# A change to a kernel

A Trainium2 kernel in Tile. Each change is traced through the code before it is run; then its result is given, and at the end why.

## The kernel

This version passes the check below.

~~~python
from contextlib import ExitStack
import concourse.bass as bass
import concourse.tile as tile
from concourse import mybir
from concourse.masks import make_identity
from concourse._compat import with_exitstack
F32 = mybir.dt.float32
AF = mybir.ActivationFunctionType
ALU = mybir.AluOpType
AX = mybir.AxisListType
PSUM = bass.MemoryType.PSUM
EPS = 1e-5
MAX_REL = 16
MASKED = -1e30
ORDER = (7, 1, 6, 0, 5, 3, 4, 2)
@with_exitstack
def tile_attn_ffn_block(
    ctx: ExitStack,
    tc: tile.TileContext,
    x: bass.AP,
    Wq: bass.AP,
    Wk: bass.AP,
    Wv: bass.AP,
    Wp: bass.AP,
    bp: bass.AP,
    rel_table: bass.AP,
    W_r: bass.AP,
    W_k: bass.AP,
    W_v: bass.AP,
    mu_r: bass.AP,
    mu_k: bass.AP,
    out: bass.AP,
):
    nc = tc.nc
    B, T, C = x.shape
    H, _, D = Wq.shape
    P = 128
    NT = T // P
    NC = C // P
    NPAIR = H // 2
    NCP = NT // 2
    CT = 2 * P
    HB = 512
    BW = P + MAX_REL
    WL = P - 1 + BW
    QD = 32
    NQ = P // QD
    QSCALE = D**-0.5
    assert (NT, NC) == (8, 2)
    const = ctx.enter_context(tc.tile_pool(name="const", bufs=1))
    ctx.enter_context(tc.manual_schedule())
    ident = const.tile([P, P], F32, name="ident")
    make_identity(nc, ident)
    wp_sb = const.tile([P, NPAIR, C], F32, name="wp_sb")
    wrT = const.tile([P, NC, C], F32, name="wrT")
    wkT = const.tile([P, NC, C], F32, name="wkT")
    wvT = const.tile([P, NC, C], F32, name="wvT")
    bp_bc = const.tile([P, C], F32, name="bp_bc")
    mu = const.tile([P, 2, NC], F32, name="mu")
    onem = const.tile([P, 2, NC], F32, name="onem")
    bm = const.tile([P, H, BW], F32, name="bm")
    mhalf = const.tile([P, 2], F32, name="mhalf")
    nc.gpsimd.memset(mhalf, -0.5)
    dram = ctx.enter_context(tc.tile_pool(name="dram", bufs=1, space=bass.MemoryType.DRAM))
    ps_l = ctx.enter_context(tc.tile_pool(name="ps_l", bufs=1, space=PSUM))
    ps_h = ctx.enter_context(tc.tile_pool(name="ps_h", bufs=1, space=PSUM))
    ps_m = ctx.enter_context(tc.tile_pool(name="ps_m", bufs=2, space=PSUM))
    small = ctx.enter_context(tc.tile_pool(name="small", bufs=4))
    ins = ctx.enter_context(tc.tile_pool(name="ins", bufs=2))
    acts = ctx.enter_context(tc.tile_pool(name="acts", bufs=2))
    def pm_tile(name):
        return ps_m.tile([P, HB], F32, tag="pm", name=name)
    def load_rows(b, c, what):
        t = ins.tile(
            [P, 2, C], F32, tag=what, name=f"{what}_{b}_{c}", bufs=2 if what == "xin" else 1
        )
        nc.sync.dma_start(
            t, x[b, c * CT : (c + 1) * CT, :].rearrange("(n p) c -> p n c", p=P)
        )
        return t
    def load_weights(pr):
        res = []
        for name, w in (("wq", Wq), ("wk", Wk)):
            t = ins.tile([P, NC, P], F32, tag=name, name=f"{name}_{pr}")
            for cc in range(NC):
                nc.sync.dma_start(
                    t[:, cc, :].rearrange("p (h d) -> p h d", d=D),
                    w[2 * pr : 2 * pr + 2, cc * P : (cc + 1) * P, :].rearrange("h p d -> p h d"),
                )
            res.append(t)
        t = ins.tile([P, 2, NC, D], F32, tag="wv", name=f"wv_{pr}")
        nc.sync.dma_start(
            t.rearrange("p h c d -> p (h c) d"),
            Wv[2 * pr : 2 * pr + 2].rearrange("h (c p) d -> p (h c) d", p=P),
        )
        res.append(t)
        return res
    def norm_stats(src, what):
        st = small.tile([P, 2, 6], F32, tag="st", name=f"st_{what}")
        mv = small.tile([P, 2, 2], F32, tag="mv", name=f"mv_{what}")
        for i in range(2):
            nc.vector.bn_stats(st[:, i, :], src[:, i, :])
            nc.vector.bn_aggr(mv[:, i, :], st[:, i, :])
        ve = small.tile([P, 2], F32, tag="ve", name=f"ve_{what}")
        nc.vector.tensor_scalar(ve, mv[:, :, 1], EPS, None, ALU.add)
        rs = small.tile([P, 2], F32, tag="rs", name=f"rs_{what}")
        nc.gpsimd.tensor_tensor(rs, ve, mhalf, ALU.pow)
        nb = small.tile([P, 2], F32, tag="nb", name=f"nb_{what}")
        nc.vector.scalar_tensor_tensor(nb, mv[:, :, 0], -1.0, rs, ALU.mult, ALU.mult)
        return rs, nb
    def normed(dst, src, rn):
        rs, nb = rn
        for i in range(2):
            nc.gpsimd.tensor_scalar(
                dst[:, i, :], src[:, i, :], rs[:, i : i + 1], nb[:, i : i + 1], ALU.mult, ALU.add
            )
    def turned(dst, src, what):
        pm = pm_tile(f"pm_t_{what}")
        pmv = pm.rearrange("p (c t) -> p c t", c=NC)
        for k in range(2):
            for cc in range(NC):
                nc.tensor.transpose(
                    pmv[:, cc, k * P : (k + 1) * P], src[:, k, cc * P : (cc + 1) * P], ident
                )
        nc.scalar.copy(dst, pmv)
    first_rows = [load_rows(0, c, "xin") for c in range(2)]
    first_w = load_weights(0)
    with tc.tile_pool(name="prep", bufs=1) as prep:
        tab = prep.tile([P, MAX_REL + 1, H], F32, name="tab")
        nc.scalar.dma_start(
            tab.rearrange("p k h -> p (k h)"),
            rel_table[0 : MAX_REL + 1, :].rearrange("k h -> (k h)").partition_broadcast(P),
        )
        raws = []
        for src in (W_r, W_k, W_v):
            raw = prep.tile([P, NC, C], F32, tag="raw", name="raw", bufs=3)
            nc.scalar.dma_start(raw, src.rearrange("(k p) c -> p k c", p=P))
            raws.append(raw)
        nc.scalar.dma_start(bp_bc, bp.partition_broadcast(P))
        for i, m in enumerate((mu_r, mu_k)):
            nc.scalar.dma_start(mu[:, i, :], m.rearrange("(k p) -> p k", p=P))
        line = prep.tile([P, H, WL], F32, name="line")
        nc.gpsimd.memset(line[:, :, 0:P], 0.0)
        nc.gpsimd.memset(line[:, :, P + MAX_REL : WL], MASKED)
        nc.vector.tensor_tensor(
            line[:, :, P : P + MAX_REL],
            tab[:, 1 : MAX_REL + 1, :].rearrange("p k h -> p h k"),
            tab[:, 0:1, :].rearrange("p k h -> p h k").to_broadcast([P, H, MAX_REL]),
            ALU.subtract,
        )
        skew = dram.tile([P, H * WL], F32, name="skew")
        nc.sync.dma_start(skew, line.rearrange("p h w -> p (h w)"))
        moved = bass.AP(
            tensor=skew.tensor,
            offset=skew.offset + P - 1,
            ap=[[H * WL - 1, P], [WL, H], [1, BW]],
        )
        nc.sync.dma_start(bm, moved)
        nc.vector.tensor_scalar(onem, mu, -1.0, 1.0, ALU.mult, ALU.add)
        for raw, dst, scale in zip(raws, (wrT, wkT, wvT), (1.0, 1.0, 0.5)):
            pm = pm_tile("pm_w")
            pmv = pm.rearrange("p (c t) -> p c t", c=NC)
            for cc in range(NC):
                for dd in range(NC):
                    nc.tensor.transpose(
                        pmv[:, cc, dd * P : (dd + 1) * P], raw[:, dd, cc * P : (cc + 1) * P], ident
                    )
            nc.scalar.mul(dst, pmv, scale)
    nc.sync.dma_start(wp_sb, Wp.rearrange("(k p) c -> p k c", p=P))
    turnp = ctx.enter_context(tc.tile_pool(name="turnp", bufs=1))
    turn_l = turnp.tile([P, NT, NQ, 2, 2, QD], F32, name="turn_l")
    nc.vector.memset(turn_l[:, NT - 1, :, 0, :, :], 0.0)
    def stages_in(b, halves):
        for c in range(NCP):
            box = {}
            def s0(c=c, box=box):
                box["x"] = first_rows[c] if b == 0 and c < 2 else load_rows(b, c, "xin")
            def s1(c=c, box=box):
                box["rn"] = norm_stats(box["x"], f"in_{b}_{c}")
            def s2(c=c, box=box):
                xn = acts.tile([P, 2, C], F32, tag="xn", name=f"xn_in_{b}_{c}")
                normed(xn, box["x"], box["rn"])
                box["xn"] = xn
            def s3(c=c, box=box):
                if c % 2 == 0:
                    halves.append(
                        acts.tile([P, NC, HB], F32, tag=f"xnT{c // 2}", name=f"xnT_{b}_{c // 2}")
                    )
                o = (c % 2) * CT
                turned(halves[c // 2][:, :, o : o + CT], box["xn"], f"in_{b}_{c}")
            yield from (s0, s1, s2, s3)
    def stages_out(b, c, oT, ys):
        box = {}
        def s0():
            box["x"] = load_rows(b, c, "xre")
            box["ao"] = acts.tile([P, 2, C], F32, tag="ao", name=f"ao_{b}_{c}")
        def mm(k):
            def go():
                pm = pm_tile(f"pm_p_{b}_{c}_{k}")
                for pr in range(NPAIR):
                    nc.tensor.matmul(
                        pm[:, :C],
                        oT[pr, c][:, k * P : (k + 1) * P],
                        wp_sb[:, pr, :],
                        start=(pr == 0),
                        stop=(pr == NPAIR - 1),
                    )
                nc.vector.tensor_tensor(box["ao"][:, k, :], pm[:, :C], bp_bc, ALU.add)
            return go
        def s3():
            box["rn"] = norm_stats(box["ao"], f"ao_{b}_{c}")
        def s4():
            y = acts.tile([P, 2, C], F32, tag=f"y{c}", name=f"y_{b}_{c}", bufs=1)
            normed(y, box["ao"], box["rn"])
            nc.gpsimd.tensor_tensor(y, y, box["x"], ALU.add)
            ys[c] = y
        return [s0, mm(0), mm(1), s3, s4]
    def stages_ffn(b, c, ys, carry):
        box = {}
        def s0():
            box["rn"] = norm_stats(ys[c], f"y_{b}_{c}")
        def s1():
            box["yn"] = acts.tile([P, 2, C], F32, tag="xn", name=f"yn_{b}_{c}")
            normed(box["yn"], ys[c], box["rn"])
        def s2():
            ynT = acts.tile([P, NC, CT + 1], F32, tag="ynT", name=f"ynT_{b}_{c}", bufs=1)
            if c == 0:
                nc.gpsimd.memset(ynT[:, :, 0], 0.0)
            else:
                nc.gpsimd.tensor_copy(ynT[:, :, 0], carry[0])
            turned(ynT[:, :, 1 : CT + 1], box["yn"], f"y_{b}_{c}")
            if c + 1 < NCP:
                carry[:] = [small.tile([P, NC], F32, tag="carry", name=f"carry_{b}_{c}")]
                nc.gpsimd.tensor_copy(carry[0], ynT[:, :, CT])
            box["ynT"] = ynT
        def mix(w, name):
            def go():
                ynT = box["ynT"]
                t = acts.tile([P, NC, CT], F32, tag=name, name=f"{name}_{b}_{c}", bufs=1)
                for cc in range(NC):
                    nc.scalar.mul(t[:, cc, :], ynT[:, cc, 0:CT], onem[:, w, cc : cc + 1])
                    nc.vector.scalar_tensor_tensor(
                        t[:, cc, :],
                        ynT[:, cc, 1 : CT + 1],
                        mu[:, w, cc : cc + 1],
                        t[:, cc, :],
                        ALU.mult,
                        ALU.add,
                    )
                box[name] = t
            return go
        def keys():
            pm = pm_tile(f"pm_k_{b}_{c}")
            pmv = pm.rearrange("p (k f) -> p k f", k=2)
            for dd in range(NC):
                for cc in range(NC):
                    nc.tensor.matmul(
                        pmv[:, dd, :],
                        wkT[:, cc, dd * P : (dd + 1) * P],
                        box["xk"][:, cc, :],
                        start=(cc == 0),
                        stop=(cc == NC - 1),
                    )
            ka = acts.tile([P, NC, CT], F32, tag="ka", name=f"ka_{b}_{c}", bufs=1)
            nc.scalar.activation(ka, pmv, AF.Relu)
            nc.gpsimd.tensor_tensor(ka, ka, ka, ALU.mult)
            box["ka"] = ka
        def second(lhs, w, what):
            pm = pm_tile(f"pm_{what}_{b}_{c}")
            pmv = pm.rearrange("p (k f) -> p k f", k=2)
            for kk in range(2):
                for cc in range(NC):
                    nc.tensor.matmul(
                        pmv[:, kk, :],
                        lhs[:, cc, kk * P : (kk + 1) * P],
                        w[:, cc, :],
                        start=(cc == 0),
                        stop=(cc == NC - 1),
                    )
            return pmv
        def gate():
            r = acts.tile([P, 2, C], F32, tag="r", name=f"r_{b}_{c}", bufs=1)
            nc.scalar.activation(r, second(box["xr"], wrT, "r"), AF.Tanh, scale=0.5)
            box["r"] = r
        def values():
            f = acts.tile([P, 2, C], F32, tag="ao", name=f"f_{b}_{c}")
            nc.vector.scalar_tensor_tensor(
                f, box["r"], 1.0, second(box["ka"], wvT, "v"), ALU.add, ALU.mult
            )
            box["f"] = f
        def s8():
            box["rn2"] = norm_stats(box["f"], f"f_{b}_{c}")
        def s9():
            f = box["f"]
            normed(f, f, box["rn2"])
            nc.gpsimd.tensor_tensor(f, f, ys[c], ALU.add)
            nc.sync.dma_start(
                out[b, c * CT : (c + 1) * CT, :].rearrange("(n p) c -> p n c", p=P), f
            )
        return [s0, s1, s2, mix(1, "xk"), mix(0, "xr"), keys, gate, values, s8, s9]
    def project(b, pr, name, w, g, half, dst, scale):
        pm = pm_tile(f"pm_{name}_{b}_{pr}_{g}")
        for cc in range(NC):
            nc.tensor.matmul(
                pm, w[:, cc, :], half[:, cc, :], start=(cc == 0), stop=(cc == NC - 1)
            )
        nc.scalar.mul(dst[:, g * HB : (g + 1) * HB], pm, scale)
    def project_v(b, pr, w, g, half, v):
        pm = pm_tile(f"pm_v_{b}_{pr}_{g}")
        pmv = pm.rearrange("p (k f) -> p k f", f=P)
        for k in range(NT // 2):
            for cc in range(NC):
                nc.tensor.matmul(
                    pmv[:, k, :],
                    half[:, cc, k * P : (k + 1) * P],
                    w[:, :, cc, :],
                    start=(cc == 0),
                    stop=(cc == NC - 1),
                )
        nc.scalar.copy(v[:, g * NT // 2 : (g + 1) * NT // 2, :], pmv)
    def scores(st, tb):
        n = (tb + 1) * P
        pool, size, tag = (ps_l, T, "sl") if n > HB else (ps_h, HB, "sh")
        s = pool.tile([P, 2, size], F32, tag=tag, name=f"s_{st['what']}_{tb}")
        for c0 in range(0, n, HB):
            c1 = min(n, c0 + HB)
            for hh in range(2):
                rows = slice(hh * D, (hh + 1) * D)
                nc.tensor.matmul(
                    s[:, hh, c0:c1],
                    st["q"][rows, tb * P : (tb + 1) * P],
                    st["k"][rows, c0:c1],
                    start=True,
                    stop=True,
                )
        return s
    def attend(st, k, o):
        pm = pm_tile(f"pm_o_{st['what']}_{k}")
        d = st["d"][k]
        long = 2 * k + 2 > NT // 2
        for jt in range(2 * k + 2):
            for hh in range(2):
                rows = slice(hh * D, (hh + 1) * D)
                if not long:
                    t0 = 0 if jt <= 2 * k else 1
                    dst = pm[rows, t0 * P : CT].rearrange("p (t j) -> p t j", j=P)
                    src = d[:, jt, t0:2, hh, :]
                elif jt <= 2 * k:
                    dst = pm[rows, :CT].rearrange("p (g j) -> p g j", j=QD)
                    src = d[:, jt, :, :, hh, :].rearrange("p q t j -> p (q t) j")
                else:
                    dst = pm[rows, :CT].rearrange("p (q t j) -> p q t j", t=2, j=QD)[:, :, 1, :]
                    src = d[:, jt, :, 1, hh, :]
                nc.tensor.matmul(
                    dst,
                    st["v"][:, jt, rows],
                    src,
                    start=(jt == 0),
                    stop=(jt == 2 * k + 1),
                )
        if long:
            nc.scalar.copy(
                o.rearrange("p (t q j) -> p t q j", t=2, j=QD),
                pm[:, :CT].rearrange("p (q t j) -> p t q j", t=2, j=QD),
            )
        else:
            nc.scalar.copy(o, pm[:, :CT])
    units = [(b, pr) for b in range(B) for pr in range(NPAIR)]
    NU = len(units)
    xnT = {b: [] for b in range(B)}
    oT = {b: {} for b in range(B)}
    ys = {b: {} for b in range(B)}
    state = {}
    weights = {0: first_w}
    def unit(u):
        if u not in state:
            b, pr = units[u]
            state[u] = {
                "what": f"{b}_{pr}",
                "q": acts.tile([P, T], F32, tag="q", name=f"q_{b}_{pr}"),
                "k": acts.tile([P, T], F32, tag="k", name=f"k_{b}_{pr}"),
                "v": acts.tile([P, NT, P], F32, tag="v", name=f"v_{b}_{pr}"),
                "d": {},
            }
        return state[u]
    def do_qk(u, name, g):
        if u < NU:
            b, pr = units[u]
            i, scale = {"q": (0, QSCALE), "k": (1, 1.0)}[name]
            project(b, pr, name, weights[u][i], g, xnT[b][g], unit(u)[name], scale)
    def do_v(u, g):
        b, pr = units[u]
        project_v(b, pr, weights[u][2], g, xnT[b][g], unit(u)["v"])
    def do_av(u, k):
        if u >= 0:
            b, pr = units[u]
            o = acts.tile([P, CT], F32, tag=f"oT{k}", name=f"oT_{b}_{pr}_{k}", bufs=NPAIR + 1)
            attend(state[u], k, o)
            oT[b][pr, k] = o
    def soft_a(u, tb, s):
        n = (tb + 1) * P
        w = min(n, BW)
        pr = units[u][1]
        nc.vector.tensor_tensor(
            s[:, :, n - w : n], s[:, :, n - w : n], bm[:, 2 * pr : 2 * pr + 2, BW - w :], ALU.add
        )
        nmax = small.tile([P, 2], F32, tag="nmax", name=f"nmax_{u}_{tb}")
        nc.vector.tensor_reduce(nmax, s[:, :, :n], AX.X, ALU.max, negate=True)
        tot = small.tile([P, 2], F32, tag="tot", name=f"tot_{u}_{tb}")
        return {"u": u, "tb": tb, "s": s, "nmax": nmax, "tot": tot, "p": []}
    def soft_exp(z, hh):
        n = (z["tb"] + 1) * P
        size, tag = (T, "pl") if n > HB else (HB, "ph")
        p = acts.tile([P, size], F32, tag=tag, name=f"p_{z['u']}_{z['tb']}_{hh}", bufs=3)
        nc.scalar.activation(
            p[:, :n],
            z["s"][:, hh, :n],
            AF.Exp,
            bias=z["nmax"][:, hh : hh + 1],
            scale=1.0,
            accum_out=z["tot"][:, hh : hh + 1],
        )
        z["p"].append(p)
    def soft_scale(z):
        n = (z["tb"] + 1) * P
        rcp = small.tile([P, 2], F32, tag="rcp", name=f"rcp_{z['u']}_{z['tb']}")
        nc.vector.reciprocal(rcp, z["tot"])
        for hh in range(2):
            p = z["p"][hh]
            nc.gpsimd.tensor_scalar(
                p[:, :n], p[:, :n], rcp[:, hh : hh + 1], 1.0, ALU.mult, ALU.mult
            )
    def turn_long(z, hh):
        tb = z["tb"]
        n = (tb + 1) * P
        nc.vector.transpose(
            turn_l[:, : tb + 1, :, tb % 2, hh, :].rearrange("p a r j -> p (a r) j"),
            z["p"][hh][:, :n].rearrange("p (a j) -> p a j", j=QD),
        )
    def shuffle(u, k):
        nj = 2 * k + 2
        d = turnp.tile([P, NT, NQ, 2, 2, QD], F32, tag="dl", name=f"d_{u}_{k}")
        for r in range(NQ):
            for q in range(NQ):
                nc.sync.dma_start(
                    d[r * QD : (r + 1) * QD, :nj, q, :, :, :].rearrange("p a t h j -> p a (t h j)"),
                    turn_l[q * QD : (q + 1) * QD, :nj, r, :, :, :].rearrange(
                        "p a t h j -> p a (t h j)"
                    ),
                )
        state[u]["d"][k] = d
    def turn_short(z):
        tb, u = z["tb"], z["u"]
        k, m = tb // 2, tb + 1
        if tb % 2:
            state[u]["d"][k] = turnp.tile(
                [P, NT // 2, 2, 2, P], F32, tag="dh", name=f"d_{u}_{k}"
            )
        d = state[u]["d"][k]
        both = 2 * m * P <= HB
        for hh in range(2):
            if hh == 0 or not both:
                pm = pm_tile(f"pm_x_{u}_{tb}_{hh}")
                pmv = pm.rearrange("p (a j) -> p a j", j=P)
            o = hh * m if both else 0
            for j in range(m):
                nc.tensor.transpose(pmv[:, o + j, :], z["p"][hh][:, j * P : (j + 1) * P], ident)
            if not both:
                nc.scalar.copy(d[:, :m, tb % 2, hh, :], pmv[:, :m, :])
        if both:
            nc.scalar.copy(
                d[:, :m, tb % 2, :, :], pmv[:, : 2 * m, :].rearrange("p (h a) j -> p a h j", h=2)
            )
    steps = [(u, tb) for u in range(NU) for tb in ORDER]
    def run_all(stages):
        for s in stages:
            s()
    run_all(stages_in(0, xnT[0]))
    for name in "kq":
        for g in range(2):
            do_qk(0, name, g)
    out_q, ffn_q, in_q, carry = [], [], [], []
    started = [False] * B
    live = {}
    live[0] = scores(unit(0), ORDER[0])
    soft = {}
    for i in range(len(steps) + 2):
        u, it = divmod(i, NT)
        b = min(u, NU - 1) // NPAIR
        pr = u % NPAIR
        if i + 1 < len(steps):
            nu, ntb = steps[i + 1]
            live[i + 1] = scores(unit(nu), ntb)
        fill = []
        if it == 0 and u < NU:
            fill = [lambda: do_v(u, 0)]
            if u + 1 < NU:
                weights[u + 1] = load_weights(units[u + 1][1])
            if pr == 0 and b + 1 < B:
                in_q = list(stages_in(b + 1, xnT[b + 1]))
        elif it == 1 and u < NU:
            fill = [lambda: do_v(u, 1)]
        elif it == 2:
            fill = [lambda: do_av(u - 1, 2)]
        elif it == 3:
            fill = [lambda: do_av(u - 1, 1)]
        elif it == 4:
            fill = [lambda: do_qk(u + 1, "k", 0), lambda: do_qk(u + 1, "q", 1)]
        elif it == 5:
            fill = [lambda: do_qk(u + 1, "k", 1)]
        elif it == 6:
            fill = [lambda: do_av(u, 3), lambda: do_qk(u + 1, "q", 0)]
        elif it == 7:
            fill = [lambda: do_av(u, 0)]
        if fill:
            fill[0]()
        if i < len(steps):
            soft[i] = soft_a(*steps[i], live.pop(i))
            soft_exp(soft[i], 0)
        for f in fill[1:]:
            f()
        if i < len(steps):
            soft_exp(soft[i], 1)
        if 0 <= i - 1 < len(steps):
            soft_scale(soft[i - 1])
        if i - 2 >= 0:
            z = soft.pop(i - 2)
            if z["tb"] >= NT // 2:
                for hh in range(2):
                    turn_long(z, hh)
                if z["tb"] % 2 == 0:
                    shuffle(z["u"], z["tb"] // 2)
            else:
                turn_short(z)
        done = None
        if it in (6, 7) and pr == NPAIR - 1 and u < NU:
            done = (b, 3 if it == 6 else 0)
        elif it in (2, 3) and pr == 0 and u > 0 and u < NU:
            done = (b - 1, 2 if it == 2 else 1)
        if ffn_q and it != 6:
            ffn_q.pop(0)()
        if out_q:
            out_q.pop(0)()
            if 0 in ys[turn_of] and not ffn_q and not started[turn_of]:
                started[turn_of] = True
                for c in range(NCP):
                    ffn_q += stages_ffn(turn_of, c, ys[turn_of], carry)
        if done:
            turn_of = done[0]
            out_q += stages_out(*done, oT[done[0]], ys[done[0]])
        if in_q and it % 2 == 1:
            in_q.pop(0)()
        if u < NU and it == 3 and pr == NPAIR - 1:
            run_all(in_q)
            in_q = []
    run_all(out_q)
    b = B - 1
    for k in (2, 1):
        do_av(NU - 1, k)
    for k in (2, 1):
        run_all(stages_out(b, k, oT[b], ys[b]))
    for c in [] if started[b] else range(NCP):
        run_all(stages_ffn(b, c, ys[b], carry))
    run_all(ffn_q)
_INS = [
    "L0_attn_x",
    "L0_attn_Wq",
    "L0_attn_Wk",
    "L0_attn_Wv",
    "L0_attn_Wp",
    "L0_attn_bp",
    "L0_attn_rel_table",
    "L0_ffn_W_r",
    "L0_ffn_W_k",
    "L0_ffn_W_v",
    "L0_ffn_mu_r",
    "L0_ffn_mu_k",
]
_OUTS = [((8, 1024, 256), "float32")]
def kernel(**inputs):
    import numpy as _np
    import concourse.bacc as _bacc
    import concourse.tile as _tile
    from concourse import mybir as _mybir
    from concourse.bass_utils import run_bass_kernel_spmd as _run
    nc = _bacc.Bacc("TRN2", target_bir_lowering=False, num_devices=1)
    arrays, args = {}, []
    for name in _INS:
        a = _np.ascontiguousarray(inputs[name])
        arrays[f"in_{name}_dram"] = a
        args.append(nc.dram_tensor(f"in_{name}_dram", a.shape, _mybir.dt.from_np(a.dtype), kind="ExternalInput").ap())
    for i, (shape, dtype) in enumerate(_OUTS):
        dt = _mybir.dt.from_np(_np.dtype(dtype))
        args.append(nc.dram_tensor(f"out_{i}_dram", shape, dt, kind="ExternalOutput").ap())
    with _tile.TileContext(nc) as tc:
        tile_attn_ffn_block(tc, *args)
    r = _run(nc, [arrays], core_ids=[0])
    got = tuple(r.results[0][f"out_{i}_dram"] for i in range(len(_OUTS)))
    return got[0]
~~~

## The check

Each version is built for the chip and then run in the instruction-level simulator with its race detector on. The run must end, and the outputs must be finite and agree with the reference within bounds. A version can fail by a data race, a semaphore race, a deadlock, NaN or inf, wrong values, a read of memory that it has not written, or a refusal by the build. The simulator fills memory that was never written with NaN and refuses most reads of bytes that still belong to an earlier tile. Tile gives a tile its slot at its first write; tiles of one tag take their slots in the order in which the code first writes them, while other ready work may be reordered; a deadlock over slots is found when the kernel is built.

## Change 1, to the kernel above

~~~diff
--- before.py
+++ after.py
@@ -78,38 +78,42 @@
             t, x[b, c * CT : (c + 1) * CT, :].rearrange("(n p) c -> p n c", p=P)
         )
         return t
-    def load_weights(pr):
+    def load_wqk(pr):
         res = []
         for name, w in (("wq", Wq), ("wk", Wk)):
-            t = ins.tile([P, NC, P], F32, tag=name, name=f"{name}_{pr}")
+            t = ins.tile([P, NC, P], F32, tag=name, name=f"{name}_{pr}", bufs=1)
             for cc in range(NC):
                 nc.sync.dma_start(
                     t[:, cc, :].rearrange("p (h d) -> p h d", d=D),
                     w[2 * pr : 2 * pr + 2, cc * P : (cc + 1) * P, :].rearrange("h p d -> p h d"),
                 )
             res.append(t)
-        t = ins.tile([P, 2, NC, D], F32, tag="wv", name=f"wv_{pr}")
+        return res
+    def load_wv(pr):
+        t = ins.tile([P, 2, NC, D], F32, tag="wv", name=f"wv_{pr}", bufs=1)
         nc.sync.dma_start(
             t.rearrange("p h c d -> p (h c) d"),
             Wv[2 * pr : 2 * pr + 2].rearrange("h (c p) d -> p (h c) d", p=P),
         )
-        res.append(t)
-        return res
+        return [t]
     def norm_stats(src, what):
         st = small.tile([P, 2, 6], F32, tag="st", name=f"st_{what}")
         mv = small.tile([P, 2, 2], F32, tag="mv", name=f"mv_{what}")
         for i in range(2):
             nc.vector.bn_stats(st[:, i, :], src[:, i, :])
+        for i in range(2):
             nc.vector.bn_aggr(mv[:, i, :], st[:, i, :])
         ve = small.tile([P, 2], F32, tag="ve", name=f"ve_{what}")
         nc.vector.tensor_scalar(ve, mv[:, :, 1], EPS, None, ALU.add)
+        nm = small.tile([P, 2], F32, tag="nm", name=f"nm_{what}")
+        nc.vector.tensor_scalar(nm, mv[:, :, 0], -1.0, None, ALU.mult)
+        return ve, nm
+    def normed(dst, src, rn, what):
+        ve, nm = rn
         rs = small.tile([P, 2], F32, tag="rs", name=f"rs_{what}")
         nc.gpsimd.tensor_tensor(rs, ve, mhalf, ALU.pow)
         nb = small.tile([P, 2], F32, tag="nb", name=f"nb_{what}")
-        nc.vector.scalar_tensor_tensor(nb, mv[:, :, 0], -1.0, rs, ALU.mult, ALU.mult)
-        return rs, nb
-    def normed(dst, src, rn):
-        rs, nb = rn
+        nc.gpsimd.tensor_tensor(nb, nm, rs, ALU.mult)
         for i in range(2):
             nc.gpsimd.tensor_scalar(
                 dst[:, i, :], src[:, i, :], rs[:, i : i + 1], nb[:, i : i + 1], ALU.mult, ALU.add
@@ -123,105 +127,60 @@
                     pmv[:, cc, k * P : (k + 1) * P], src[:, k, cc * P : (cc + 1) * P], ident
                 )
         nc.scalar.copy(dst, pmv)
-    first_rows = [load_rows(0, c, "xin") for c in range(2)]
-    first_w = load_weights(0)
-    with tc.tile_pool(name="prep", bufs=1) as prep:
-        tab = prep.tile([P, MAX_REL + 1, H], F32, name="tab")
-        nc.scalar.dma_start(
-            tab.rearrange("p k h -> p (k h)"),
-            rel_table[0 : MAX_REL + 1, :].rearrange("k h -> (k h)").partition_broadcast(P),
-        )
-        raws = []
-        for src in (W_r, W_k, W_v):
-            raw = prep.tile([P, NC, C], F32, tag="raw", name="raw", bufs=3)
-            nc.scalar.dma_start(raw, src.rearrange("(k p) c -> p k c", p=P))
-            raws.append(raw)
-        nc.scalar.dma_start(bp_bc, bp.partition_broadcast(P))
-        for i, m in enumerate((mu_r, mu_k)):
-            nc.scalar.dma_start(mu[:, i, :], m.rearrange("(k p) -> p k", p=P))
-        line = prep.tile([P, H, WL], F32, name="line")
-        nc.gpsimd.memset(line[:, :, 0:P], 0.0)
-        nc.gpsimd.memset(line[:, :, P + MAX_REL : WL], MASKED)
-        nc.vector.tensor_tensor(
-            line[:, :, P : P + MAX_REL],
-            tab[:, 1 : MAX_REL + 1, :].rearrange("p k h -> p h k"),
-            tab[:, 0:1, :].rearrange("p k h -> p h k").to_broadcast([P, H, MAX_REL]),
-            ALU.subtract,
-        )
-        skew = dram.tile([P, H * WL], F32, name="skew")
-        nc.sync.dma_start(skew, line.rearrange("p h w -> p (h w)"))
-        moved = bass.AP(
-            tensor=skew.tensor,
-            offset=skew.offset + P - 1,
-            ap=[[H * WL - 1, P], [WL, H], [1, BW]],
-        )
-        nc.sync.dma_start(bm, moved)
-        nc.vector.tensor_scalar(onem, mu, -1.0, 1.0, ALU.mult, ALU.add)
-        for raw, dst, scale in zip(raws, (wrT, wkT, wvT), (1.0, 1.0, 0.5)):
-            pm = pm_tile("pm_w")
-            pmv = pm.rearrange("p (c t) -> p c t", c=NC)
-            for cc in range(NC):
-                for dd in range(NC):
-                    nc.tensor.transpose(
-                        pmv[:, cc, dd * P : (dd + 1) * P], raw[:, dd, cc * P : (cc + 1) * P], ident
-                    )
-            nc.scalar.mul(dst, pmv, scale)
-    nc.sync.dma_start(wp_sb, Wp.rearrange("(k p) c -> p k c", p=P))
-    turnp = ctx.enter_context(tc.tile_pool(name="turnp", bufs=1))
-    turn_l = turnp.tile([P, NT, NQ, 2, 2, QD], F32, name="turn_l")
-    nc.vector.memset(turn_l[:, NT - 1, :, 0, :, :], 0.0)
-    def stages_in(b, halves):
-        for c in range(NCP):
-            box = {}
-            def s0(c=c, box=box):
-                box["x"] = first_rows[c] if b == 0 and c < 2 else load_rows(b, c, "xin")
-            def s1(c=c, box=box):
-                box["rn"] = norm_stats(box["x"], f"in_{b}_{c}")
-            def s2(c=c, box=box):
-                xn = acts.tile([P, 2, C], F32, tag="xn", name=f"xn_in_{b}_{c}")
-                normed(xn, box["x"], box["rn"])
-                box["xn"] = xn
-            def s3(c=c, box=box):
-                if c % 2 == 0:
-                    halves.append(
-                        acts.tile([P, NC, HB], F32, tag=f"xnT{c // 2}", name=f"xnT_{b}_{c // 2}")
-                    )
-                o = (c % 2) * CT
-                turned(halves[c // 2][:, :, o : o + CT], box["xn"], f"in_{b}_{c}")
-            yield from (s0, s1, s2, s3)
+    def stages_in(b, c, halves):
+        box = {}
+        def s0():
+            box["x"] = load_rows(b, c, "xin")
+        def s1():
+            box["rn"] = norm_stats(box["x"], f"in_{b}_{c}")
+        def s2():
+            box["xn"] = acts.tile([P, 2, C], F32, tag="xn", name=f"xn_in_{b}_{c}")
+            normed(box["xn"], box["x"], box["rn"], f"in_{b}_{c}")
+        def s3():
+            if c % 2 == 0:
+                halves.append(
+                    acts.tile([P, NC, HB], F32, tag=f"xnT{c // 2}", name=f"xnT_{b}_{c // 2}")
+                )
+            o = (c % 2) * CT
+            turned(halves[c // 2][:, :, o : o + CT], box["xn"], f"in_{b}_{c}")
+        return [s0, s1, s2, s3]
     def stages_out(b, c, oT, ys):
         box = {}
+        def mm(k):
+            box["pm"] = pm_tile(f"pm_p_{b}_{c}_{k}")
+            for pr in range(NPAIR):
+                nc.tensor.matmul(
+                    box["pm"][:, :C],
+                    oT[pr, c][:, k * P : (k + 1) * P],
+                    wp_sb[:, pr, :],
+                    start=(pr == 0),
+                    stop=(pr == NPAIR - 1),
+                )
+        def bias(k):
+            nc.vector.tensor_tensor(box["ao"][:, k, :], box["pm"][:, :C], bp_bc, ALU.add)
         def s0():
             box["x"] = load_rows(b, c, "xre")
             box["ao"] = acts.tile([P, 2, C], F32, tag="ao", name=f"ao_{b}_{c}")
-        def mm(k):
-            def go():
-                pm = pm_tile(f"pm_p_{b}_{c}_{k}")
-                for pr in range(NPAIR):
-                    nc.tensor.matmul(
-                        pm[:, :C],
-                        oT[pr, c][:, k * P : (k + 1) * P],
-                        wp_sb[:, pr, :],
-                        start=(pr == 0),
-                        stop=(pr == NPAIR - 1),
-                    )
-                nc.vector.tensor_tensor(box["ao"][:, k, :], pm[:, :C], bp_bc, ALU.add)
-            return go
+            mm(0)
+        def s1():
+            bias(0)
+            mm(1)
+        def s2():
+            bias(1)
+            box["rn"] = norm_stats(box["ao"], f"ao_{b}_{c}")
         def s3():
-            box["rn"] = norm_stats(box["ao"], f"ao_{b}_{c}")
-        def s4():
             y = acts.tile([P, 2, C], F32, tag=f"y{c}", name=f"y_{b}_{c}", bufs=1)
-            normed(y, box["ao"], box["rn"])
+            normed(y, box["ao"], box["rn"], f"ao_{b}_{c}")
             nc.gpsimd.tensor_tensor(y, y, box["x"], ALU.add)
             ys[c] = y
-        return [s0, mm(0), mm(1), s3, s4]
+        return [s0, s1, s2, s3]
     def stages_ffn(b, c, ys, carry):
         box = {}
         def s0():
             box["rn"] = norm_stats(ys[c], f"y_{b}_{c}")
         def s1():
             box["yn"] = acts.tile([P, 2, C], F32, tag="xn", name=f"yn_{b}_{c}")
-            normed(box["yn"], ys[c], box["rn"])
+            normed(box["yn"], ys[c], box["rn"], f"y_{b}_{c}")
         def s2():
             ynT = acts.tile([P, NC, CT + 1], F32, tag="ynT", name=f"ynT_{b}_{c}", bufs=1)
             if c == 0:
@@ -229,27 +188,29 @@
             else:
                 nc.gpsimd.tensor_copy(ynT[:, :, 0], carry[0])
             turned(ynT[:, :, 1 : CT + 1], box["yn"], f"y_{b}_{c}")
+            box["ynT"] = ynT
+        def s3():
+            ynT = box["ynT"]
             if c + 1 < NCP:
                 carry[:] = [small.tile([P, NC], F32, tag="carry", name=f"carry_{b}_{c}")]
                 nc.gpsimd.tensor_copy(carry[0], ynT[:, :, CT])
-            box["ynT"] = ynT
-        def mix(w, name):
-            def go():
-                ynT = box["ynT"]
+            for w, name in ((1, "xk"), (0, "xr")):
                 t = acts.tile([P, NC, CT], F32, tag=name, name=f"{name}_{b}_{c}", bufs=1)
                 for cc in range(NC):
                     nc.scalar.mul(t[:, cc, :], ynT[:, cc, 0:CT], onem[:, w, cc : cc + 1])
+                box[name] = t
+        def s4():
+            for w, name in ((1, "xk"), (0, "xr")):
+                for cc in range(NC):
                     nc.vector.scalar_tensor_tensor(
-                        t[:, cc, :],
-                        ynT[:, cc, 1 : CT + 1],
+                        box[name][:, cc, :],
+                        box["ynT"][:, cc, 1 : CT + 1],
                         mu[:, w, cc : cc + 1],
-                        t[:, cc, :],
+                        box[name][:, cc, :],
                         ALU.mult,
                         ALU.add,
                     )
-                box[name] = t
-            return go
-        def keys():
+        def s5():
             pm = pm_tile(f"pm_k_{b}_{c}")
             pmv = pm.rearrange("p (k f) -> p k f", k=2)
             for dd in range(NC):
@@ -261,10 +222,8 @@
                         start=(cc == 0),
                         stop=(cc == NC - 1),
                     )
-            ka = acts.tile([P, NC, CT], F32, tag="ka", name=f"ka_{b}_{c}", bufs=1)
-            nc.scalar.activation(ka, pmv, AF.Relu)
-            nc.gpsimd.tensor_tensor(ka, ka, ka, ALU.mult)
-            box["ka"] = ka
+            box["ka"] = acts.tile([P, NC, CT], F32, tag="ka", name=f"ka_{b}_{c}", bufs=1)
+            nc.scalar.activation(box["ka"], pmv, AF.Relu)
         def second(lhs, w, what):
             pm = pm_tile(f"pm_{what}_{b}_{c}")
             pmv = pm.rearrange("p (k f) -> p k f", k=2)
@@ -278,26 +237,26 @@
                         stop=(cc == NC - 1),
                     )
             return pmv
-        def gate():
-            r = acts.tile([P, 2, C], F32, tag="r", name=f"r_{b}_{c}", bufs=1)
-            nc.scalar.activation(r, second(box["xr"], wrT, "r"), AF.Tanh, scale=0.5)
-            box["r"] = r
-        def values():
+        def s6():
+            nc.gpsimd.tensor_tensor(box["ka"], box["ka"], box["ka"], ALU.mult)
+            box["r"] = acts.tile([P, 2, C], F32, tag="r", name=f"r_{b}_{c}", bufs=1)
+            nc.scalar.activation(box["r"], second(box["xr"], wrT, "r"), AF.Tanh, scale=0.5)
+        def s7():
+            box["pv"] = second(box["ka"], wvT, "v")
+        def s8():
             f = acts.tile([P, 2, C], F32, tag="ao", name=f"f_{b}_{c}")
-            nc.vector.scalar_tensor_tensor(
-                f, box["r"], 1.0, second(box["ka"], wvT, "v"), ALU.add, ALU.mult
-            )
+            nc.vector.scalar_tensor_tensor(f, box["r"], 1.0, box["pv"], ALU.add, ALU.mult)
             box["f"] = f
-        def s8():
-            box["rn2"] = norm_stats(box["f"], f"f_{b}_{c}")
+            box["rn2"] = norm_stats(f, f"f_{b}_{c}")
         def s9():
             f = box["f"]
-            normed(f, f, box["rn2"])
+            normed(f, f, box["rn2"], f"f_{b}_{c}")
             nc.gpsimd.tensor_tensor(f, f, ys[c], ALU.add)
+        def s10():
             nc.sync.dma_start(
-                out[b, c * CT : (c + 1) * CT, :].rearrange("(n p) c -> p n c", p=P), f
+                out[b, c * CT : (c + 1) * CT, :].rearrange("(n p) c -> p n c", p=P), box["f"]
             )
-        return [s0, s1, s2, mix(1, "xk"), mix(0, "xr"), keys, gate, values, s8, s9]
+        return [s0, s1, s2, s3, s4, s5, s6, s7, s8, s9, s10]
     def project(b, pr, name, w, g, half, dst, scale):
         pm = pm_tile(f"pm_{name}_{b}_{pr}_{g}")
         for cc in range(NC):
@@ -371,7 +330,7 @@
     oT = {b: {} for b in range(B)}
     ys = {b: {} for b in range(B)}
     state = {}
-    weights = {0: first_w}
+    weights = {}
     def unit(u):
         if u not in state:
             b, pr = units[u]
@@ -394,10 +353,11 @@
     def do_av(u, k):
         if u >= 0:
             b, pr = units[u]
-            o = acts.tile([P, CT], F32, tag=f"oT{k}", name=f"oT_{b}_{pr}_{k}", bufs=NPAIR + 1)
+            o = acts.tile([P, CT], F32, tag=f"oT{k}", name=f"oT_{b}_{pr}_{k}", bufs=NPAIR)
             attend(state[u], k, o)
             oT[b][pr, k] = o
-    def soft_a(u, tb, s):
+    def soft_max(i, s):
+        u, tb = steps[i]
         n = (tb + 1) * P
         w = min(n, BW)
         pr = units[u][1]
@@ -407,29 +367,27 @@
         nmax = small.tile([P, 2], F32, tag="nmax", name=f"nmax_{u}_{tb}")
         nc.vector.tensor_reduce(nmax, s[:, :, :n], AX.X, ALU.max, negate=True)
         tot = small.tile([P, 2], F32, tag="tot", name=f"tot_{u}_{tb}")
-        return {"u": u, "tb": tb, "s": s, "nmax": nmax, "tot": tot, "p": []}
-    def soft_exp(z, hh):
-        n = (z["tb"] + 1) * P
-        size, tag = (T, "pl") if n > HB else (HB, "ph")
-        p = acts.tile([P, size], F32, tag=tag, name=f"p_{z['u']}_{z['tb']}_{hh}", bufs=3)
-        nc.scalar.activation(
-            p[:, :n],
-            z["s"][:, hh, :n],
-            AF.Exp,
-            bias=z["nmax"][:, hh : hh + 1],
-            scale=1.0,
-            accum_out=z["tot"][:, hh : hh + 1],
-        )
-        z["p"].append(p)
+        return {"u": u, "tb": tb, "n": n, "s": s, "nmax": nmax, "tot": tot, "p": []}
+    def soft_exp(z):
+        size, tag, bufs = (T, "pl", 4) if z["n"] > HB else (HB, "ph", 3)
+        for hh in range(2):
+            p = acts.tile([P, size], F32, tag=tag, name=f"p_{z['u']}_{z['tb']}_{hh}", bufs=bufs)
+            nc.scalar.activation(
+                p[:, : z["n"]],
+                z["s"][:, hh, : z["n"]],
+                AF.Exp,
+                bias=z["nmax"][:, hh : hh + 1],
+                scale=1.0,
+                accum_out=z["tot"][:, hh : hh + 1],
+            )
+            z["p"].append(p)
+    def soft_rcp(z):
+        z["rcp"] = small.tile([P, 2], F32, tag="rcp", name=f"rcp_{z['u']}_{z['tb']}")
+        nc.vector.reciprocal(z["rcp"], z["tot"])
     def soft_scale(z):
-        n = (z["tb"] + 1) * P
-        rcp = small.tile([P, 2], F32, tag="rcp", name=f"rcp_{z['u']}_{z['tb']}")
-        nc.vector.reciprocal(rcp, z["tot"])
         for hh in range(2):
-            p = z["p"][hh]
-            nc.gpsimd.tensor_scalar(
-                p[:, :n], p[:, :n], rcp[:, hh : hh + 1], 1.0, ALU.mult, ALU.mult
-            )
+            p = z["p"][hh][:, : z["n"]]
+            nc.gpsimd.tensor_scalar(p, p, z["rcp"][:, hh : hh + 1], 1.0, ALU.mult, ALU.mult)
     def turn_long(z, hh):
         tb = z["tb"]
         n = (tb + 1) * P
@@ -439,7 +397,7 @@
         )
     def shuffle(u, k):
         nj = 2 * k + 2
-        d = turnp.tile([P, NT, NQ, 2, 2, QD], F32, tag="dl", name=f"d_{u}_{k}")
+        d = turnp.tile([P, nj, NQ, 2, 2, QD], F32, tag=f"d{k}", name=f"d_{u}_{k}")
         for r in range(NQ):
             for q in range(NQ):
                 nc.sync.dma_start(
@@ -472,72 +430,125 @@
                 d[:, :m, tb % 2, :, :], pmv[:, : 2 * m, :].rearrange("p (h a) j -> p a h j", h=2)
             )
     steps = [(u, tb) for u in range(NU) for tb in ORDER]
-    def run_all(stages):
-        for s in stages:
-            s()
-    run_all(stages_in(0, xnT[0]))
-    for name in "kq":
-        for g in range(2):
-            do_qk(0, name, g)
+    def run(*lists, lag=0):
+        n = max(len(s) + i * lag for i, s in enumerate(lists))
+        for t in range(n):
+            for i, s in enumerate(lists):
+                if 0 <= t - i * lag < len(s):
+                    s[t - i * lag]()
+    live = {}
+    with tc.tile_pool(name="prep", bufs=1) as prep:
+        tab = prep.tile([P, MAX_REL + 1, H], F32, name="tab")
+        nc.scalar.dma_start(
+            tab.rearrange("p k h -> p (k h)"),
+            rel_table[0 : MAX_REL + 1, :].rearrange("k h -> (k h)").partition_broadcast(P),
+        )
+        first = [stages_in(0, c, xnT[0]) for c in range(NCP)]
+        for c in range(2):
+            first[c].pop(0)()
+        weights[0] = load_wqk(0) + load_wv(0)
+        raws = []
+        for src in (W_r, W_k, W_v):
+            raw = prep.tile([P, NC, C], F32, tag="raw", name="raw", bufs=3)
+            nc.scalar.dma_start(raw, src.rearrange("(k p) c -> p k c", p=P))
+            raws.append(raw)
+        nc.scalar.dma_start(bp_bc, bp.partition_broadcast(P))
+        for i, m in enumerate((mu_r, mu_k)):
+            nc.scalar.dma_start(mu[:, i, :], m.rearrange("(k p) -> p k", p=P))
+        line = prep.tile([P, H, WL], F32, name="line")
+        nc.gpsimd.memset(line[:, :, 0:P], 0.0)
+        nc.gpsimd.memset(line[:, :, P + MAX_REL : WL], MASKED)
+        run(first[0], first[1], lag=1)
+        nc.vector.tensor_tensor(
+            line[:, :, P : P + MAX_REL],
+            tab[:, 1 : MAX_REL + 1, :].rearrange("p k h -> p h k"),
+            tab[:, 0:1, :].rearrange("p k h -> p h k").to_broadcast([P, H, MAX_REL]),
+            ALU.subtract,
+        )
+        for c in range(2, NCP):
+            first[c].pop(0)()
+        skew = dram.tile([P, H * WL], F32, name="skew")
+        nc.sync.dma_start(skew, line.rearrange("p h w -> p (h w)"))
+        moved = bass.AP(
+            tensor=skew.tensor,
+            offset=skew.offset + P - 1,
+            ap=[[H * WL - 1, P], [WL, H], [1, BW]],
+        )
+        nc.sync.dma_start(bm, moved)
+        do_qk(0, "k", 0)
+        do_qk(0, "q", 0)
+        run(first[2], first[3], lag=1)
+        do_qk(0, "k", 1)
+        do_qk(0, "q", 1)
+        weights[1] = load_wqk(1)
+        live[0] = scores(unit(0), ORDER[0])
+        nc.vector.tensor_scalar(onem, mu, -1.0, 1.0, ALU.mult, ALU.add)
+        for raw, dst, scale in zip(raws, (wrT, wkT, wvT), (1.0, 1.0, 0.5)):
+            pm = pm_tile("pm_w")
+            pmv = pm.rearrange("p (c t) -> p c t", c=NC)
+            for cc in range(NC):
+                for dd in range(NC):
+                    nc.tensor.transpose(
+                        pmv[:, cc, dd * P : (dd + 1) * P], raw[:, dd, cc * P : (cc + 1) * P], ident
+                    )
+            nc.scalar.mul(dst, pmv, scale)
+    nc.sync.dma_start(wp_sb, Wp.rearrange("(k p) c -> p k c", p=P))
+    turnp = ctx.enter_context(tc.tile_pool(name="turnp", bufs=1))
+    turn_l = turnp.tile([P, NT, NQ, 2, 2, QD], F32, name="turn_l")
+    nc.vector.memset(turn_l[:, NT - 1, :, 0, :, :], 0.0)
+    soft = {0: soft_max(0, live.pop(0))}
     out_q, ffn_q, in_q, carry = [], [], [], []
     started = [False] * B
-    live = {}
-    live[0] = scores(unit(0), ORDER[0])
-    soft = {}
+    turn_of = -1
     for i in range(len(steps) + 2):
         u, it = divmod(i, NT)
-        b = min(u, NU - 1) // NPAIR
-        pr = u % NPAIR
+        b, pr = divmod(u, NPAIR)
         if i + 1 < len(steps):
             nu, ntb = steps[i + 1]
             live[i + 1] = scores(unit(nu), ntb)
-        fill = []
+        if it == 2 and u + 1 < NU:
+            weights[u + 1] += load_wv(units[u + 1][1])
+        if it == 7 and u + 2 < NU:
+            weights[u + 2] = load_wqk(units[u + 2][1])
+        if it == 0 and pr == 0 and b + 1 < B:
+            in_q = sum((stages_in(b + 1, c, xnT[b + 1]) for c in range(NCP)), [])
+        if i < len(steps):
+            soft_exp(soft[i])
+        if i < len(steps) and i % 2:
+            soft_rcp(soft[i])
+        if i + 1 < len(steps):
+            soft[i + 1] = soft_max(i + 1, live.pop(i + 1))
+        if i < len(steps) and i % 2 == 0:
+            soft_rcp(soft[i])
+        if i < len(steps):
+            soft_scale(soft[i])
+        old = soft.pop(i - 2) if i >= 2 else None
+        if old and i % 2 == 0:
+            for hh in range(2):
+                turn_long(old, hh)
+            if old["tb"] % 2 == 0:
+                shuffle(old["u"], old["tb"] // 2)
         if it == 0 and u < NU:
-            fill = [lambda: do_v(u, 0)]
-            if u + 1 < NU:
-                weights[u + 1] = load_weights(units[u + 1][1])
-            if pr == 0 and b + 1 < B:
-                in_q = list(stages_in(b + 1, xnT[b + 1]))
+            do_v(u, 0)
+            do_qk(u + 1, "k", 0)
         elif it == 1 and u < NU:
-            fill = [lambda: do_v(u, 1)]
+            do_v(u, 1)
         elif it == 2:
-            fill = [lambda: do_av(u - 1, 2)]
+            do_av(u - 1, 3)
         elif it == 3:
-            fill = [lambda: do_av(u - 1, 1)]
+            do_av(u - 1, 1)
         elif it == 4:
-            fill = [lambda: do_qk(u + 1, "k", 0), lambda: do_qk(u + 1, "q", 1)]
+            do_qk(u + 1, "k", 1)
         elif it == 5:
-            fill = [lambda: do_qk(u + 1, "k", 1)]
+            do_qk(u + 1, "q", 1)
         elif it == 6:
-            fill = [lambda: do_av(u, 3), lambda: do_qk(u + 1, "q", 0)]
-        elif it == 7:
-            fill = [lambda: do_av(u, 0)]
-        if fill:
-            fill[0]()
-        if i < len(steps):
-            soft[i] = soft_a(*steps[i], live.pop(i))
-            soft_exp(soft[i], 0)
-        for f in fill[1:]:
-            f()
-        if i < len(steps):
-            soft_exp(soft[i], 1)
-        if 0 <= i - 1 < len(steps):
-            soft_scale(soft[i - 1])
-        if i - 2 >= 0:
-            z = soft.pop(i - 2)
-            if z["tb"] >= NT // 2:
-                for hh in range(2):
-                    turn_long(z, hh)
-                if z["tb"] % 2 == 0:
-                    shuffle(z["u"], z["tb"] // 2)
-            else:
-                turn_short(z)
-        done = None
-        if it in (6, 7) and pr == NPAIR - 1 and u < NU:
-            done = (b, 3 if it == 6 else 0)
-        elif it in (2, 3) and pr == 0 and u > 0 and u < NU:
-            done = (b - 1, 2 if it == 2 else 1)
-        if ffn_q and it != 6:
+            do_qk(u + 1, "q", 0)
+            do_av(u - 1, 2)
+        if old and i % 2:
+            turn_short(old)
+        if it == 7:
+            do_av(u, 0)
+        if ffn_q:
             ffn_q.pop(0)()
         if out_q:
             out_q.pop(0)()
@@ -545,23 +556,21 @@
                 started[turn_of] = True
                 for c in range(NCP):
                     ffn_q += stages_ffn(turn_of, c, ys[turn_of], carry)
+        done = None
+        if it == 7 and pr == NPAIR - 1:
+            done = (b, 0)
+        elif it in (2, 3, 6) and pr == 0 and 0 < u < NU:
+            done = (b - 1, {2: 3, 3: 1, 6: 2}[it])
         if done:
             turn_of = done[0]
             out_q += stages_out(*done, oT[done[0]], ys[done[0]])
         if in_q and it % 2 == 1:
             in_q.pop(0)()
-        if u < NU and it == 3 and pr == NPAIR - 1:
-            run_all(in_q)
-            in_q = []
-    run_all(out_q)
     b = B - 1
-    for k in (2, 1):
+    for k in (3, 1, 2):
         do_av(NU - 1, k)
-    for k in (2, 1):
-        run_all(stages_out(b, k, oT[b], ys[b]))
-    for c in [] if started[b] else range(NCP):
-        run_all(stages_ffn(b, c, ys[b], carry))
-    run_all(ffn_q)
+    run(out_q, *(stages_out(b, k, oT[b], ys[b]) for k in (3, 1, 2)), lag=3)
+    run(*(stages_ffn(b, c, ys[b], carry) for c in range(NCP)), lag=3)
 _INS = [
     "L0_attn_x",
     "L0_attn_Wq",
~~~

### Trace

1. Hunks in order.
 - `load_weights` splits into `load_wqk` and `load_wv`; tags wq, wk, wv go to `bufs=1`.
 - `norm_stats` returns `ve, nm` (new tag "nm"); `normed` computes rs and nb on gpsimd.
 - The prologue moves below; `stages_in` becomes one list per chunk.
 - `stages_out` and `stages_ffn` are cut differently; PSUM tiles `box["pm"]` and `box["pv"]` now live across stages.
 - `oT{k}` has `bufs=NPAIR`. "pl" has 4 buffers.
 - `shuffle` uses tags d3 and d2 instead of "dl".
 - The prologue and main loop are rewritten: `soft_max` one step ahead, new positions for do_qk, do_v, do_av, `turn_short` and `turn_long`. The forced flush of in_q goes.
 - `turn_short` itself lies between two hunks (both offset by 42 lines), so it is unchanged, tag "dh" included.

2. Sizes. `(h d)` fills P with h=2, so D=64. H is not printed. In the passing kernel, y3 (`bufs=1`) of the next batch must come after the 40th ffn pop, at seven pops per unit. With NPAIR=6 only 38 pops precede it, so NPAIR is at least 7. NPAIR=8 (H=16) is taken.

3. Weights. Can a single wq/wk slot be overwritten too early? Reads of `weights[u+1]` come at it 0, 4, 6 and 5, and `load_wqk` for u+2 is issued at it 7, after all of them. wv: `do_v` at it 0 and 1, `load_wv` for u+1 at it 2. In the prologue `weights[1] = load_wqk(1)` follows all four `do_qk(0, ...)` calls. Every key exists: weights[u+1] is set at it 7 of u-1, then extended at it 2. Closed.

4. in_q. Is xnT of the next batch complete before `do_qk(u + 1, "k", 0)` at it 0 of the last pair? There are 16 stages and four pops per unit, so the queue is empty after unit 3 of 8. The last pair is unit 7, so the reads find written bytes.

5. normed. gpsimd reads `nm` and `rs`, both SBUF, and `mhalf` has been memset. `nb` = -mean·rs as before. f's `normed(f, f, ...)` still follows `norm_stats`. These operands and values hold.

6. SBUF sum, in bytes per partition, with small tiles rounded to 32.
 - const: 512+8192+6144+1024+9216+96 = 25184.
 - small: (64+9·32)·4 = 1408.
 - ins: 3·1024+4096+2048 = 9216.
 - acts: xn 4096, xnT 16384, ao 4096, y 8192, ynT 2080, xk and xr 4096, ka 2048, r 2048, q and k 16384, v 8192, oT 32768, pl 16384, ph 6144; total 122912.
 - turnp: turn_l 16384, d3 16384, d2 12288, dh 8192; total 53248.
 - The sum is 211968. The Trainium skill's SBUF page gives about 208 KiB usable. It fits by about 900 bytes, under this rounding.

7. d3 and d2. tb 7 (it 0) and tb 6 (it 2) are turned at it 2 and it 4; `shuffle(u, 3)` runs at it 4. `do_av(u - 1, 3)` reads at it 2 of the next unit, before the next d3 write at it 4. tb 4 (it 6) is turned at it 0 of the next unit, giving d2; it is read at it 6 there, and the next write comes at it 0 of the unit after. One slot each suffices.

8. dh. This tag serves k=0 and k=1 with the single slot of `tc.tile_pool(name="turnp", bufs=1)`. By hand for unit 0:
 - it 3: old is step 1, tb=1. `if tb % 2` makes d_0_0 under "dh".
 - it 5: old is step 3, tb=0, which fills the rest of d_0_0.
 - it 7: old is step 5, and ORDER[5]=3, so tb=3 and k=1. A new tile d_0_1 is made under "dh".
 - The reader of d_0_0 is `do_av(u, 0)` at it 7. In the old text it was `fill[0]()`, issued before `turn_short(z)`. In the new text the order is `if old and i % 2: turn_short(old)` and only then `if it == 7: do_av(u, 0)`.
 So the first write of d_0_1 stands in the code before the last reads of d_0_0.

9. Could reordering save it, with attend(0) running ahead on the tensor engine? For tb=3, m=4 and `both = 2 * m * P <= HB` is 1024 <= 512, false. Two PSUM tiles pm_x_0_3_0 and pm_x_0_3_1 are taken from tag "pm", whose pool has `bufs=2`. Each is released by its `nc.scalar.copy(d[:, :m, tb % 2, hh, :], pmv[:, :m, :])`. The first copy needs the dh slot, so both wait for d_0_0 to be released. attend's `pm_tile(f"pm_o_...")` is third in the "pm" order; its first matmul needs the slot of pm_x_0_3_0. The cycle: pm_o waits for the copy, the copy waits for dh, dh waits for attend's matmuls, and these write pm_o. Tiles of one tag are first written in code order, so pm_o cannot overtake. No schedule breaks this.

10. The other dh turn: `do_av(u - 1, 1)` at it 3 stands before `turn_short` of tb=1 in that same iteration, so k=1 to k=0 is in order. Only the it 7 turn is reversed.

11. PSUM tiles held over stages. pm_p from stages_out s0 is read by bias one iteration later. At unit 8 it 1, for example, do_v takes a "pm" slot while bias(0) comes at that iteration's end. Vector work ahead of bias does not read that pm, so a cycle is not shown here; in any case it comes after unit 0.

12. ffn and out queues. For batch 0, c0's y is ready at unit 8 it 3, c3's at it 7, and c1's and c2's at unit 9 it 3 and 7. The 44 ffn pops run from unit 8 it 4 to unit 13 it 7, before y0 of the next batch. c1's s0 falls at unit 9 it 7, after ys[1] is set. The tail calls `do_av` for 3, 1, 2 with all d entries present. No fault here.

13. Weighing. Space is tight but fits. The certain fault is the reversed order at it 7 of unit 0: a circular wait over the single dh slot and the two pm slots, present on every schedule and met while the kernel is being built. The forecast is a deadlock.

Verdict before the run: it deadlocks (chance of passing: 4 in 100).

### Result

The version deadlocked.

~~~text
DeadlockException: Deadlock detected!
Tile pm_o_0_0_0_528 (needed by I-529, InstMatmult from kernel.py::313) is waiting for a slot of tag 'pm' of pool 'ps_m' (bufs=2); all of that tag's slots are held by pm_x_0_3_0_515, pm_x_0_3_1_521.
Tile d_0_1_514 (needed by I-520, InstTensorCopy from kernel.py::427) is waiting for a slot of tag 'dh' of pool 'turnp' (bufs=1); all of that tag's slots are held by d_0_0_383.
If the tiles on a line above must be live at the same time, raise bufs= for their tag or give some of them another tag.
  line 604, in kernel: with _tile.TileContext(nc) as tc:
~~~

## Trying a fix

Step 8 found this fault and step 9 closed the cycle: d_0_1_514 waits at I-520 for the one 'dh' slot held by d_0_0_383, while pm_o_0_0_0_528, whose matmuls would free it, waits at I-529 for 'pm'. The attend call must precede the turn.

~~~diff
--- before.py
+++ after.py
@@ -545,8 +545,8 @@
             do_qk(u + 1, "q", 0)
             do_av(u - 1, 2)
+        elif it == 7:
+            do_av(u, 0)
         if old and i % 2:
             turn_short(old)
-        if it == 7:
-            do_av(u, 0)
         if ffn_q:
             ffn_q.pop(0)()
~~~

d_0_0 is complete after it 5, so its readers can now run before d_0_1 takes the slot; k=1 is already read at it 3 before the next turn. No space is added. The remaining risk is 'pm': pm_p and pv live across stages, and with three 'ph' buffers the second exp needs a later turn. From unit 8 on, that holds only if ready copies may overtake a blocked exp. A pass is more likely than not. Chance of passing: 62 in 100.

The patched version deadlocked.

~~~text
DeadlockException: Deadlock detected!
Tile p_8_1_1_2808 (needed by I-2809, InstActivation from kernel.py::375) is waiting for a slot of tag 'ph' of pool 'acts' (bufs=3); all of that tag's slots are held by p_7_2_0_2706, p_7_2_1_2708, p_8_1_0_2806.
Tile pm_x_7_2_0_2828 (needed by I-2829, InstMatmult from kernel.py::425) is waiting for a slot of tag 'pm' of pool 'ps_m' (bufs=2); all of that tag's slots are held by pm_p_0_0_0_2792, pm_v_1_0_1_2818.
If the tiles on a line above must be live at the same time, raise bufs= for their tag or give some of them another tag.
  line 604, in kernel: with _tile.TileContext(nc) as tc:
~~~

### A second try, on top of the first

The run shows the first fault gone and another, hidden behind it, now visible. Unit 8 tb 1 is step 65. The fourth exp tile, p_8_1_1_2808, needs a 'ph' slot that turn_short must free. Its transposes need 'pm', held by pm_p_0_0_0_2792, left over from s0 at step 64, and pm_v_1_0_1_2818. The bias follows soft_rcp, which needs that exp; the pm_v copy likely queues behind it on the scalar engine. Keeping box["pm"] and box["pv"] across stages set this off. To be held at the same time, two steps of two exp tiles need four 'ph' buffers. Step 6 leaves about 900 bytes and a fourth takes 2048, so xin and xre must share two slots, since the main loop holds at most one of each. This keeps the held PSUM tiles the change wanted.

~~~diff
--- before.py
+++ after.py
@@ -73,5 +73,5 @@
     def load_rows(b, c, what):
         t = ins.tile(
-            [P, 2, C], F32, tag=what, name=f"{what}_{b}_{c}", bufs=2 if what == "xin" else 1
+            [P, 2, C], F32, tag="xin", name=f"{what}_{b}_{c}", bufs=2
         )
         nc.sync.dma_start(
@@ -370,5 +370,5 @@
         return {"u": u, "tb": tb, "n": n, "s": s, "nmax": nmax, "tot": tot, "p": []}
     def soft_exp(z):
-        size, tag, bufs = (T, "pl", 4) if z["n"] > HB else (HB, "ph", 3)
+        size, tag, bufs = (T, "pl", 4) if z["n"] > HB else (HB, "ph", 4)
         for hh in range(2):
             p = acts.tile([P, size], F32, tag=tag, name=f"p_{z['u']}_{z['tb']}_{hh}", bufs=bufs)
~~~

With four 'ph' slots an exp needs only a turn from an earlier iteration, so soft_rcp and then the bias or the values product can free 'pm' even when pm_p and pv hold both slots. The SBUF sum stays at 211968 bytes. The new risk is the shared xin tag, but the prologue uses no xre and later stages hold one row tile each. A third hidden wait or a value fault remains possible, yet a pass is likely. Chance of passing: 82 in 100.

The patched version passed the check.

The run confirms that the two edits together with the moved `do_av(u, 0)` let the check pass, though it was not run on a chip; neither edit was tested alone. That the `pm_v` copy queued behind the exp stays an inference, as the try's "likely" says. The second try named `box["pv"]` as well, but only `box["pm"]` took part in this deadlock: `stages_ffn` is first popped at unit 8 it 4, after the step that hung. The patch cures the fault for the check and keeps the held PSUM tiles. It gives up separate row buffers: three slots become two, which narrows how far row loads can run ahead.

## Why change 1 failed

A slot is reused only after its readers, and tiles of one tag are first written in code order. In the passing kernel `fill[0]()` ran `do_av(u, 0)` before `turn_short(z)`, which kept the reader of k=0 ahead of the next "dh" tile.

The runs showed a second rule: a wait for a buffer must not depend on work that cannot run until the waiting instruction does, whether that work is queued behind it on its own engine or held by a chain of waits through other engines. With three "ph" buffers, the second exp of a short step needs the turn of the short step two earlier, and that turn is written later in the same iteration. This was safe in the passing kernel for two reasons. Each `stages_out` and `stages_ffn` stage released its "pm" tile within the stage, and each fill's "pm" copy stood before the second exp. The change carried PSUM tiles into the next iteration and put both exps ahead of the fills. The fourth "ph" buffer removes the dependence, since the turn it needs then belongs to the previous short step's iteration.

On a chip. The build stops while the instructions are being ordered, so no program exists and nothing reaches a chip.

The trace in hindsight. Steps 8 and 9 decided the first deadlock. Step 11 looked at the very place of the second, unit 8 it 1, but asked only whether the vector work ahead of bias reads that "pm" tile. It did not follow `soft_rcp` back through the exp to the "ph" slots and the later `turn_short`, and step 12 found no fault there either. The first failure hid it, because it came in unit 0.

In step 2, NPAIR=8 was a guess. The second message settles it: unit 8 appears there as batch 1, pair 0. Step 6's sum keeps its value under the patched version, whose two edits add and remove 2048 bytes. That version passed, so the space fits, though the exact margin is not shown.

To carry over. When a loop's calls are reordered around a tag with few slots, check whether the old tile's last reader still stands before the new tile's first write. Where it does not, check whether that reader can still run: it must not queue behind the waiting write, nor need slots of another tag whose release depends on that write. Where a tile is kept across iterations, follow the instruction that frees it back through each wait, including waits for buffers of other tags.
